# A change to a kernel

A Trainium2 kernel in Tile for eight cores. Each change is traced through the code before it is run; then its result is given, and at the end why.

## The inputs

From the reference program:

~~~python
kernel_name = 'mk_vit_tower_cls_d1_tok_img256_r4_7a7680'
~~~

The reference program's inputs, by name, type and shape, before any split over the cores:

~~~text
x: bfloat16 [8, 64, 64, 64]
cls_tok: bfloat16 [1, 1, 64]
L0_tok_conv1_w: bfloat16 [16, 64]
L0_tok_conv1_b: bfloat16 [16]
L0_tok_bn_gamma: bfloat16 [16]
L0_tok_bn_beta: bfloat16 [16]
L0_tok_bn_mean: bfloat16 [16]
L0_tok_bn_var: bfloat16 [16]
L0_tok_conv2_w: bfloat16 [9, 16]
L0_tok_conv2_b: bfloat16 [9]
L0_attn_W_Q: bfloat16 [64, 64]
L0_attn_W_K: bfloat16 [64, 64]
L0_attn_W_V: bfloat16 [64, 64]
L0_ffn_attention_mask: bfloat16 [8, 1, 1, 1024]
L0_ffn_wr: bfloat16 [64, 1]
L0_ffn_br: bfloat16 [1]
L0_ffn_w1: bfloat16 [64, 256]
L0_ffn_b1: bfloat16 [256]
L0_ffn_w2: bfloat16 [256, 64]
L0_ffn_b2: bfloat16 [64]
~~~

## The kernel

This version passes the check below. Parts that the changes do not touch are left out, as marked.

~~~python
import numpy as np
import ml_dtypes
from concourse import bass, mybir
from concourse.libnrt import (
    get_dma_mask_from_physical,
    logical_to_physical_core_id,
    PhysicalAddress,
)
BF = mybir.dt.bfloat16
F32 = mybir.dt.float32
ACT = mybir.ActivationFunctionType
ALU = mybir.AluOpType
AX = mybir.AxisListType
bf16 = ml_dtypes.bfloat16
GAMMA = 0.96875
EPS = 1e-5
KSEL = 2047
T = 16
ROUNDS = 4
C0 = (-6.25, -4.5, -3.0, -2.0, -1.25, -0.75, -0.375, -0.125, 0.125, 0.375, 0.75, 1.25, 2.0, 3.0, 4.5, 6.25)
def input_shard_spec():
    return {"x": (("core_a", "core_b", "hbm"), None, None, None)}
# ... lines 23 to 34 left out
    def expand(tab, f, signed):
        v = tab * f
        out = np.empty((64, 4096))
        out[0::2] = v * (sgn[0] if signed else 1.0)
        out[1::2] = v * (sgn[1] if signed else 1.0)
        o5 = out.reshape(64, 4, 2, 512)
        return np.concatenate([o5[:, :, 0].reshape(64, 2048), o5[:, :, 1].reshape(64, 2048)], axis=0)
# ... lines 42 to 46 left out
    idn = np.eye(128)
# ... lines 48 to 69 left out
    rsel = np.zeros((128, 128))
# ... lines 71 to 78 left out
    first = [idn, rsel, sel.reshape(128, 128), mg, mhh]
    rest = [shm, shp, cblk, cdup, tri, ones, blk]
    return np.concatenate(first, axis=1).astype(bf16), np.concatenate(rest, axis=1).astype(bf16)
PE, DV, AC, PO = "PE", "DV", "AC", "PO"
NBANKS = 7
CKEYS = ("wrow", "cp0", "cp1", "cp2", "cp3")
VAR = {}
for nm in ("pk001 pk101 pk111 pk121 pk201 pk211 pk221 pk200 pk301 pk311 pk321 pk300 pk302 Q0 Q1 Q2 Q3 sT10 sT11 sT12").split():
    VAR[nm] = "P"
def var(name):
    return VAR.get(name, "D" if name[0] in "pt" else "")
PRIO = {}
class Plan:
    def __init__(self):
        self.ops = []
    def op(self, name, eng, cost, fn, r=(), w=(), bank=None, tail=0.0, mode=0):
        self.ops.append(
            dict(name=name, eng=eng, cost=cost, fn=fn, r=list(r), w=[name] + list(w) + ([bank] if bank else []), bank=bank, tail=tail, mode=mode)
        )
# ... lines 98 to 114 left out
        def lat(p, o):
            if p["eng"] == PE:
                return 0.0 if o["eng"] == PE else 0.2
            return 0.15
# ... lines 119 to 122 left out
        def rank(o):
            stack = [o]
            while stack:
                a = stack[-1]
                todo = [c for c in a["succ"] if c["i"] not in prios]
                if todo:
                    stack.extend(todo)
                    continue
                stack.pop()
                prios[a["i"]] = a["cost"] + max([a["tail"]] + [lat(a, c) + prios[c["i"]] for c in a["succ"]])
            return prios[o["i"]]
# ... lines 134 to 189 left out
def kernel(tc, ins, outs):
# ... lines 191 to 205 left out
    scal_c = np.concatenate(
        [
            (np.array(C0)[rep_] + 8.25)[:, None],
            np.tile(width[:-1], (128, 1)),
            np.tile(width[1:] - width[:-1], (128, 1)),
# ... lines 211 to 218 left out
    d_ca = nc.inline_tensor(ca_np, name="ca")
    d_cb = nc.inline_tensor(cb_np, name="cb")
    d_smf = nc.inline_tensor(smallf, name="smf")
    import contextlib
    with contextlib.ExitStack() as es:
        P = es.enter_context(tc.tile_pool(name="main", bufs=1))
        PR = es.enter_context(tc.tile_pool(name="rot", bufs=3))
        PSA = es.enter_context(tc.psum_pool(name="psa", bufs=7))
        PSC = es.enter_context(tc.psum_pool(name="psc", bufs=1))
        def bankA(name, shape=(128, 512), dt=F32):
            return PSA.tile(list(shape), dt, tag="A", name=name)
        bankB = bankA
        def bankC(name, shape=(128, 512), dt=F32):
            return PSC.tile(list(shape), dt, tag="C", name=name)
        recv = P.tile([128, 4, 8, 2, 256], BF, name="recv")
        recvc = P.tile([1, 8, 64], BF, name="recvc")
        x = ins["x"]
        nc.scalar.preload_act_table_set("natural_log_exp_and_others")
        xc = P.tile([128, 32, 64], BF, name="xc", tag="xc")
        ca = P.tile([128, ca_np.shape[1]], BF, name="ca")
        cb_ = P.tile([128, cb_np.shape[1]], BF, name="cb_")
        w1raw = P.tile([16, 64], BF, name="w1raw")
        vecs = P.tile([16, 5], BF, name="vecs")
        w2raw = P.tile([9, 16], BF, name="w2raw")
        b2k = P.tile([128, 9], BF, name="b2k")
        smf = P.tile([128, nsmall], F32, name="smf")
        wall = P.tile([64, 192], BF, name="wall")
        wf1 = P.tile([64, 256], BF, name="wf1")
        wf2 = P.tile([128, 2, 64], BF, name="wf2")
        tabs = P.tile([128, 4, 4, 512], BF, name="tabs", tag="t16")
        c0b = P.tile([128, 1], BF, name="c0b")
        wr = P.tile([64, 1], BF, name="wr")
        br = P.tile([128, 1], BF, name="br")
        b1f = P.tile([128, 2], BF, name="b1f")
        b2rep = P.tile([128, 64], BF, name="b2rep")
# ... lines 254 to 286 left out
        idn = ca[:, 0:128]
        rsel = ca[0:16, 128:256]
# ... lines 289 to 299 left out
        E_ = mybir.EngineType
        es2 = contextlib.ExitStack()
        es2.enter_context(tc.manual_schedule(engines={E_.PE, E_.DVE, E_.Activation, E_.Pool}))
        zw = P.tile([128, 512], BF, name="zw")
# ... lines 304 to 307 left out
        epst = P.tile([128, 1], F32, name="epst")
        nc.vector.memset(epst[:], EPS)
        w1pad = P.tile([128, 4, 144], BF, name="w1pad")
        nc.vector.memset(w1pad[:], 0.0)
        y = P.tile([128, 8, 66], BF, name="y")
        nc.vector.memset(y[:, :, 0:1], 0.0)
        nc.vector.memset(y[:, :, 65:66], 0.0)
        xt = P.tile([128, 32, 66], BF, name="xt")
        nc.vector.memset(xt[:, :, 0:1], 0.0)
        nc.vector.memset(xt[:, :, 65:66], 0.0)
        w1d = P.tile([16, 64, 2], BF, name="w1d")
# ... lines 319 to 321 left out
        wblk = P.tile([128, 5, 128], BF, name="wblk")
        nc.vector.memset(wblk[:], 0.0)
        w1f = P.tile([128, 2, 256], BF, name="w1f")
        nc.vector.memset(w1f[:], 0.0)
        wrb = P.tile([128, 2], BF, name="wrb")
        nc.vector.memset(wrb[:], 0.0)
        wgt = P.tile([128, 33], F32, name="wgt")
        nc.vector.memset(wgt[:, 32:33], -3.0e38)
        wrg = P.tile([128, 640], BF, name="wrg")
# ... lines 331 to 339 left out
        def conv1(g4):
            nc.tensor.matmul(
                yp[:],
                lhsT=w1pad[:].rearrange("p a b -> p (a b)")[:, 128 * g4 : 128 * g4 + 128],
                rhs=xc[:, 8 * g4 : 8 * g4 + 8].rearrange("p a b -> p (a b)"),
                start=(g4 == 0),
                stop=(g4 == 3),
            )
        def xtrans(rg):
            xp = (bankB if rg < 2 else bankA)("xp%d" % rg)
            for r in range(8):
                for k in range(2):
                    nc.tensor.matmul(
                        xp[64 * k : 64 * k + 64, 64 * r : 64 * r + 64],
                        lhsT=xc[:, 8 * rg + r],
                        rhs=sel[:, k],
                        start=True,
                        stop=True,
                    )
            o = xt[:, :, 1:65].rearrange("p c (a r) -> p r c a", a=2)[:, 8 * rg : 8 * rg + 8]
            i_ = xp[:].rearrange("p (r c a) -> p r c a", c=32, a=2)
            for a in range(2):
                (nc.scalar.copy if a else nc.vector.tensor_copy)(o[:, :, :, a], i_[:, :, :, a])
        xtrans(0)
        xtrans(1)
        conv1(0)
        conv1(1)
        pv = bankB("pv", [128, 5])
        nc.tensor.matmul(pv[:], lhsT=rsel, rhs=vecs[:], start=True, stop=True)
        conv1(2)
        conv1(3)
        p2 = bankB("p2", [128, 9])
        w2rep = P.tile([9, 8, 16], BF, name="w2rep")
        nc.vector.tensor_copy(w2rep[:], w2raw[:].unsqueeze(1).to_broadcast([9, 8, 16]))
        nc.tensor.matmul(p2[:], lhsT=w2rep[:].rearrange("p a b -> p (a b)"), rhs=idn[0:9, 0:9], start=True, stop=True)
        vec = P.tile([128, 5], F32, name="vec")
        nc.vector.tensor_copy(vec[:], pv[:])
        bsc = P.tile([128, 2], F32, name="bsc")
        nc.scalar.activation(bsc[:, 0:1], vec[:, 0:1], ACT.Ln, bias=epst[:])
# ... lines 379 to 385 left out
        w2blk = P.tile([128, 3, 8, 3], BF, name="w2blk")
# ... lines 387 to 398 left out
        wd = P.tile([128, 3, 3, 64], BF, name="wd")
# ... lines 400 to 416 left out
        step0 = P.tile([128, 1], F32, name="step0")
        off = P.tile([128, 1], F32, name="off")
        brmoff = P.tile([128, 1], F32, name="brmoff")
        scal = P.tile([128, nscal], F32, name="scal")
# ... lines 421 to 424 left out
        S = [P.tile([128, 4, 64], BF, name="S%d" % b) for b in range(4)]
        cin = [P.tile([128, 64], BF, name="cin%d" % b) for b in range(4)]
        for b in range(1, 4):
            nc.gpsimd.memset(cin[b][64:128], 0.0)
        hT = P.tile([128, 2048], BF, name="hT")
        hn = P.tile([128, 2048], BF, name="hn")
        QK = [P.tile([128, 2048], BF, name="Q"), P.tile([128, 2048], BF, name="K")]
        Q, K = QK
        V = P.tile([128, 16, 128], BF, name="V")
        ktok = P.tile([128, 16, 128], BF, name="ktok")
        sT = P.tile([128, 16, 2, 128], BF, name="sT")
        h1T = P.tile([128, 2048], BF, name="h1T")
        z = P.tile([128, 2048], BF, name="z")
        A = P.tile([128, 4, 2, 4, 64], BF, name="A")
        urow = P.tile([128, 513], F32, name="urow")
        nc.gpsimd.memset(urow[:, 512:513], -3.0e38)
        G = P.tile([128, 2, 2, 4, 4, 128], BF, name="G", tag="t16")
        O = P.tile([128, 4, 2, 4, 64], BF, name="O", tag="xc")
        oc = P.tile([1, 64], BF, name="oc")
        mw = P.tile([128, 33], F32, name="mw")
        wful = P.tile([128, 33], F32, name="wful")
        b1 = P.tile([128, 2], F32, name="b1")
        bk = {}
        tl = {}
        def bank(key, shape=(128, 512), dt=F32):
            if key not in bk:
                bk[key] = (bankC if key in CKEYS else bankA)(key, shape, dt)
            return bk[key]
        def tmp(key, shape, dt=BF, tag=None):
            if key not in tl:
                tl[key] = P.tile(list(shape), dt, name=key, **({"tag": tag} if tag else {}))
            return tl[key]
        def zj(t, b, j):
            return t[:, 512 * b : 512 * b + 512].rearrange("p (q j) -> p j q", j=4)[:, j]
        def copy_of(name):
            return nc.vector.tensor_copy if var(name) == "D" else nc.scalar.copy
        pl = Plan()
        MODE = {"pw": 1, "pf": 1, "opC": 3, "sp": 3, "ap": 0, "fp": 0, "ys": 0, "cp": 0, "pc": 0, "pyc": 0, "cc": 0, "cv": 0, "cq": 0, "cd": 0, "ca": 0}
        def pe_op(name, cost, fn, bank, r=(), w=()):
            pl.op(name, PE, cost, fn, r=r, w=w, bank=bank, mode=MODE.get(name.rstrip("_0123"), 2))
        mm = nc.tensor.matmul
        def mm2(out, lhsT, rhs, **kw):
            for dd in range(2):
                rs = slice(64 * dd, 64 * dd + 64)
                mm(out[rs], lhsT=lhsT[:, rs], rhs=rhs, **kw)
        def f():
            mm(bank("pw")[:, 0:192], lhsT=cdup, rhs=wall[:], start=True, stop=True)
        pe_op("pw_", 0.1, f, "pw")
        for half in range(2):
            rs = slice(64 * half, 64 * half + 64)
            def f(rs=rs):
                nc.scalar.copy(wblk[rs, 0:5:2, rs], bank("pw")[rs, 0:192].rearrange("p (a c) -> p a c", a=3))
            pl.op("wb%d" % half, AC, 0.21, f, r=["pw"], w=["wblk"])
            def f(rs=rs):
                o = wblk[rs, 1:4:2, rs].rearrange("p a (i two) -> p a i two", two=2)
                i_ = bank("pw")[rs, 0:128].rearrange("p (a i two) -> p a i two", a=2, two=2)
                nc.vector.tensor_copy(o[:, :, :, 0], i_[:, :, :, 1])
                nc.vector.tensor_copy(o[:, :, :, 1], i_[:, :, :, 0])
            pl.op("wc%d" % half, DV, 0.26, f, r=["pw"], w=["wblk"])
        def f():
            pf = bank("pf")
            mm(pf[:, 0:256], lhsT=cdup, rhs=wf1[:], start=True, stop=True)
            mm(pf[:, 256:257], lhsT=cdup, rhs=wr[:], start=True, stop=True)
            mm(pf[:, 257:258], lhsT=wr[:].to_broadcast([64, 128]), rhs=wr[:], start=True, stop=True)
        pe_op("pf_", 0.2, f, "pf", r=["hT0"])
        def f():
            for half in range(2):
                rs = slice(64 * half, 64 * half + 64)
                nc.vector.tensor_copy(wrb[rs, half : half + 1], bank("pf")[rs, 256:257])
            nc.vector.tensor_scalar(step0[:], bank("pf")[:, 257:258], 1e-30, None, ALU.max)
        pl.op("wrb", DV, 0.2, f, r=["pf"])
        def f():
            g = wrg[:].rearrange("p (b c) -> p b c", b=4)
            for k in range(2):
                rs = slice(64 * k, 64 * k + 64)
                nc.vector.tensor_copy(
                    g[rs, :, 16 * k : 16 * k + 16], bank("pf")[rs, 256:257].unsqueeze(1).to_broadcast([64, 4, 16])
                )
        pl.op("wrg", DV, 0.27, f, r=["pf"])
        for half in range(2):
            def f(half=half):
                rs = slice(64 * half, 64 * half + 64)
                nc.scalar.copy(w1f[rs, half], bank("pf")[rs, 0:256])
            pl.op("w1f%d" % half, AC, 0.27, f, r=["pf"], w=["w1f"])
        def f():
            nc.scalar.activation(step0[:], step0[:], ACT.Ln)
            nc.scalar.activation(step0[:], step0[:], ACT.Exp, scale=0.5)
        pl.op("step0", AC, 0.33, f, r=["wrb"])
        def f():
            nc.vector.tensor_scalar(off[:], step0[:], 8.25, None, ALU.mult)
            nc.vector.tensor_scalar(scal[:], scal_k, step0[:], None, ALU.mult)
            nc.vector.tensor_tensor(brmoff[:], br[:], off[:], ALU.subtract)
        pl.op("off", DV, 0.3, f, r=["step0"])
        def col(name, n=1, dt=F32):
            return tmp("cls_" + name, [128, n], dt)
        def cls_ln(src, key, n):
            def f():
                mm(bank("cc" + n, (128, 1))[:], lhsT=cblk, rhs=src, start=True, stop=True)
            pe_op("cc_" + n, 0.07, f, "cc" + n, r=[key])
            def f():
                nc.scalar.activation(col("sq" + n, 1, BF)[:], bank("cc" + n)[:], ACT.Square)
            pl.op("csq" + n, AC, 0.15, f, r=["cc" + n])
            def f():
                mm(bank("cv" + n, (128, 1))[:], lhsT=blk, rhs=col("sq" + n)[:], start=True, stop=True)
            pe_op("cv_" + n, 0.07, f, "cv" + n, r=["csq" + n])
            def f():
                nc.scalar.activation(col("sd" + n)[:], bank("cv" + n)[:], ACT.Ln, bias=epst[:])
                nc.scalar.activation(col("sd" + n)[:], col("sd" + n)[:], ACT.Exp, scale=-0.5)
            pl.op("csd" + n, AC, 0.4, f, r=["cv" + n])
            def f():
                nc.vector.tensor_mul(col("z" + n, 1, BF)[:], src, col("sd" + n)[:])
# ... lines 536 to 538 left out
        def f():
            nc.scalar.copy(col("c0", 1, BF)[:], c0b[:])
# ... lines 541 to 543 left out
        def f():
            q = bank("cq", (128, 131))
            for i, wi in enumerate((0, 2, 4)):
                mm(q[:, i : i + 1], lhsT=wblk[:, wi], rhs=col("z1")[:], start=True, stop=True)
            mm(q[:, 3:131], lhsT=col("z1")[:].to_broadcast([128, 128]), rhs=wblk[:, 4], start=True, stop=True)
        pe_op("cq_", 0.25, f, "cq", r=["cz1", "wblk"])
        def f():
            nc.vector.tensor_copy(col("qkv", 3)[:], bank("cq")[:, 0:3])
        pl.op("cqkv", DV, 0.07, f, r=["cq"])
        def f():
            nc.vector.tensor_scalar(cin[0][:], bank("cq")[:, 3:67], col("qkv")[:, 1:2], a64, ALU.mult, ALU.mult)
        pl.op("cin0", DV, 0.19, f, r=["cq", "cqkv"])
        def f():
            nc.vector.tensor_mul(col("qk", 1, BF)[:], col("qkv")[:, 0:1], col("qkv")[:, 1:2])
        pl.op("cqk", DV, 0.08, f, r=["cqkv"])
        def f():
            mm(bank("cd", (128, 1))[:], lhsT=blk, rhs=col("qk")[:], start=True, stop=True)
        pe_op("cd_", 0.07, f, "cd", r=["cqk"])
        def f():
            nc.vector.tensor_scalar(col("dot")[:], bank("cd")[:], col("qkv")[:, 2:3], 64.0, ALU.mult, ALU.mult)
            nc.vector.tensor_add(col("h1", 1, BF)[:], col("dot")[:], c0b[:])
# ... lines 565 to 568 left out
        def f():
            a = bank("ca", (128, 129))
            mm(a[:, 0:128], lhsT=col("h1")[:].to_broadcast([128, 128]), rhs=idn, start=True, stop=False)
            mm(a[:, 0:128], lhsT=z_c[:].to_broadcast([128, 128]), rhs=cblk, start=False, stop=False)
            mm(a[:, 128:129], lhsT=wrg[:, 0:128], rhs=z_c[:], start=False, stop=True)
        pe_op("ca_", 0.15, f, "ca", r=["cz2", "wrg"])
        ac = P.tile([1, 64], F32, name="ac")
        def f():
            nc.vector.tensor_scalar(urow[0:16, 512:513], bank("ca")[0:16, 128:129], off[0:16, :], None, ALU.add)
            nc.vector.tensor_copy(wgt[0:1, 32:33], urow[0:1, 512:513])
            nc.vector.tensor_copy(ac[:], bank("ca")[0:1, 0:64])
            nc.gpsimd.tensor_copy(recvc[:, 0], ac[:])
        pl.op("ucls", DV, 0.3, f, r=["ca", "off"], w=["ac"])
        ALLK = [(dj, di) for dj in range(3) for di in (0, 2, 1)]
        def block(b):
            B = str(b)
# ... lines 585 to 589 left out
                def f(dj=dj, di=di, nm=nm):
                    src = xt[:, 8 * b : 8 * b + 8, di : di + 64]
                    eng = nc.gpsimd if var(nm) == "P" else nc.vector
                    eng.tensor_tensor(
                        tmp(nm, [128, 8, 64], tag="pk%d%d%d" % (b % 3, dj, di))[:], src, wd[:, di, dj].unsqueeze(1).to_broadcast([128, 8, 64]), ALU.mult
                    )
                pl.op(nm, *((PO, 1.107) if var(nm) == "P" else (DV, 0.335)), f, r=["hq0%d%d" % (dj, di)] if b == 3 else [])
                def f(dj=dj, nm=nm):
                    mm2(
                        bank("hp" + B)[:],
                        lhsT=shift[dj],
                        rhs=tl[nm][:].rearrange("p a b -> p (a b)"),
                        start=(cnt[0] == 0),
                        stop=(cnt[0] == 8),
                    )
                    cnt[0] += 1
                pe_op("hq%d%d%d" % (b, dj, di), 0.262, f, "hp" + B, r=[nm])
            def f():
                copy_of("hT" + B)(hT[:, cb], bank("hp" + B)[:])
            pl.op("hT" + B, *((DV, 0.602) if var("hT" + B) == "D" else (AC, 0.478)), f, r=["hp" + B])
            def rstd(src, key, n):
                sq, sd, lv = (tmp(a + n + B, [128, 512], F32 if a == "lv" else BF, tag=a + n + str(b % 2)) for a in ("sq", "sd", "lv"))
                def f():
                    mm2(bank("lnc" + n + B)[:], lhsT=cblk, rhs=src[:, cb], start=True, stop=True)
                pe_op("lnc_" + n + B, 0.27, f, "lnc" + n + B, r=[key])
                def f():
                    src = bank("lnc" + n + B)[:]
                    if var("sq" + n + B) == "D":
                        nc.vector.tensor_tensor(sq[:], src, src, ALU.mult)
                    else:
                        nc.scalar.activation(sq[:], src, ACT.Square)
                pl.op("sq" + n + B, *((DV, 0.602) if var("sq" + n + B) == "D" else (AC, 0.478)), f, r=["lnc" + n + B] + ([f"lnv_{n}{b - 2}"] if b > 1 else []))
                def f():
                    mm2(bank("lnv" + n + B)[:], lhsT=blk, rhs=sq[:], start=True, stop=True)
                pe_op("lnv_" + n + B, 0.27, f, "lnv" + n + B, r=["sq" + n + B])
                def f():
                    nc.scalar.activation(lv[:], bank("lnv" + n + B)[:], ACT.Ln, bias=epst[:])
                pl.op("lv" + n + B, AC, 0.571, f, r=["lnv" + n + B] + ([f"sd{n}{b - 2}"] if b > 1 else []))
                def f():
                    nc.scalar.activation(sd[:], lv[:], ACT.Exp, scale=-0.5)
                pl.op("sd" + n + B, AC, 0.52, f, r=["lv" + n + B] + ([("hn%d" if n == "1" else "z%d") % (b - 2)] if b > 1 else []))
                return sd
            sd1 = rstd(hT, "hT" + B, "1")
            def f():
                nc.vector.tensor_tensor(hn[:, cb], hT[:, cb], sd1[:], ALU.mult)
            pl.op("hn" + B, DV, 0.335, f, r=["sd1" + B])
            for which in (1, 0):
                X = "QK"[which] + B
# ... lines 638 to 640 left out
                    def f(which=which, s=s, nm=nm):
                        mm2(bank("qp" + nm)[:], lhsT=wblk[:, 2 * which + s], rhs=hn[:, cb], start=True, stop=True)
# ... lines 643 to 645 left out
                        def f(nm=nm):
                            nc.scalar.copy(tmp("r" + nm, [128, 512])[:], bank("qp" + nm)[:])
                        pl.op("r" + nm, AC, 0.478, f, r=[src_key])
                        src_key = "r" + nm
                    def f(which=which, s=s, nm=nm, v=v):
                        src = bank("qp" + nm) if v == "D" else tl["r" + nm]
                        (nc.gpsimd if v == "P" else nc.vector).tensor_tensor(
                            tmp(nm, [128, 512], tag=nm.replace(B, str(b % 2)) if s == 0 else None)[:], src[:], tabs[:, b, 2 * which + s], ALU.mult
                        )
                    pl.op(nm, *{"D": (DV, 0.602), "A": (DV, 0.335), "P": (PO, 1.105)}[v], f, r=[src_key] + (["QK"[which] + str(b - 2)] if b > 1 else []))
                onp = var(X) == "P"
                def f(which=which, X=X, onp=onp):
                    (nc.gpsimd if onp else nc.vector).tensor_add(QK[which][:, cb], tl["t%s0" % X][:], tl["t%s1" % X][:])
                pl.op(X, *((PO, 1.105) if onp else (DV, 0.335)), f, r=["t%s0" % X, "t%s1" % X])
            def f():
                for i in range(4):
                    cs = slice((i0 + i) * 128, (i0 + i) * 128 + 128)
                    mm2(bank("vp" + B)[:, 128 * i : 128 * i + 128], lhsT=hn[:, cs], rhs=wblk[:, 4], start=True, stop=True)
            pe_op("vp_" + B, 0.27, f, "vp" + B, r=["hn" + B, "wblk"])
            def f():
                copy_of("V" + B)(V[:, i0 : i0 + 4].rearrange("p a b -> p (a b)"), bank("vp" + B)[:])
            pl.op("V" + B, *((DV, 0.602) if var("V" + B) == "D" else (AC, 0.478)), f, r=["vp" + B])
            def f():
                for i in range(4):
                    cs = slice((i0 + i) * 128, (i0 + i) * 128 + 128)
                    mm2(bank("kp" + B)[:, 128 * i : 128 * i + 128], lhsT=K[:, cs], rhs=idn, start=True, stop=True)
            pe_op("kp_" + B, 0.28, f, "kp" + B, r=["K" + B])
            def f():
                copy_of("kt" + B)(ktok[:, i0 : i0 + 4].rearrange("p a b -> p (a b)"), bank("kp" + B)[:])
            pl.op("kt" + B, *((DV, 0.602) if var("kt" + B) == "D" else (AC, 0.478)), f, r=["kp" + B])
            def f():
                bank("sp0" + B)
            pe_op("sp_0" + B, 0.01, f, "sp0" + B, r=["K" + B, "Q" + B])
            def f():
                sps = [bank("sp%d" % h + B) for h in range(2)]
                for i in range(4):
                    c0 = (i0 + i) * 128
                    for part in range(2):
                        for half in range(2):
                            rs = slice(64 * half, 64 * half + 64)
                            mm(
                                sps[half][64 * part : 64 * part + 64, 128 * i : 128 * i + 128],
                                lhsT=K[rs, c0 + 64 * part : c0 + 64 * part + 64],
                                rhs=Q[rs, c0 : c0 + 128],
                                start=True,
                                stop=True,
                            )
# ... lines 693 to 698 left out
                    def f(nm=nm):
                        nc.scalar.copy(tmp("sr" + nm, [128, 512])[:], bank("sp" + nm)[:])
                    pl.op("sr" + nm, AC, 0.478, f, r=src_keys)
                    src_keys = ["sr" + nm]
                def f(half=half, nm=nm, onp=onp):
                    src = tl["sr" + nm] if onp else bank("sp" + nm)
                    (nc.gpsimd if onp else nc.vector).tensor_tensor(
                        sT[:, i0 : i0 + 4, half],
                        src[:].rearrange("p (i n) -> p i n", n=128),
                        tri.unsqueeze(1).to_broadcast([128, 4, 128]),
                        ALU.mult,
                    )
                pl.op("sT" + nm, *((PO, 1.107) if onp else (DV, 0.602)), f, r=src_keys)
            def f():
                up = bank("up" + B)
                for dd in range(2):
                    rs = slice(64 * dd, 64 * dd + 64)
                    mm(
                        up[rs, 0 : 320 - 64 * dd].rearrange("p (n v) -> p n v", v=64),
                        lhsT=idn[:, 0:64],
                        rhs=cin[b][:].unsqueeze(1).to_broadcast([128, 5 - dd, 64]),
                        start=True,
                        stop=False,
                    )
                for c in range(8):
                    half, i = c // 4, c % 4
                    for dd in range(2):
                        lo_, hi = (min(4, c + 1), 5) if dd == 0 else (max(0, c - 3), 4)
                        if lo_ == hi:
                            continue
                        mm(
                            up[64 * dd : 64 * dd + 64, 64 * lo_ : 64 * hi].rearrange("p (n v) -> p n v", v=64),
                            lhsT=ktok[:, i0 + i, 64 * half : 64 * half + 64],
                            rhs=V[:, i0 + i, 64 * half : 64 * half + 64].unsqueeze(1).to_broadcast([128, hi - lo_, 64]),
                            start=False,
                            stop=(c == 7 if dd == 0 else c == 6),
                        )
            pe_op("up_" + B, 0.9, f, "up" + B, r=["kt" + B, "V" + B, "cin" + B])
            if b < 3:
                def f():
                    nc.scalar.activation(cin[b + 1][0:64], bank("up" + B)[0:64, 256:320], ACT.Copy, scale=a1k[0:64])
                pl.op("cin%d" % (b + 1), AC, 0.2, f, r=["up" + B])
            def f():
                copy_of("S" + B)(S[b][:].rearrange("p a b -> p (a b)"), bank("up" + B)[:, 0:256])
            pl.op("S" + B, *((DV, 0.335) if var("S" + B) == "D" else (AC, 0.264)), f, r=["up" + B])
            def f():
                for half in range(2):
                    rs = slice(64 * half, 64 * half + 64)
                    mm(bank("op" + B)[rs, :], lhsT=idn[:, rs], rhs=hT[:, cb], start=True, stop=False)
            pe_op("opA" + B, 0.27, f, "op" + B, r=["hT" + B])
            def f():
                for i in range(4):
                    cs = slice(128 * i, 128 * i + 128)
                    for half in range(2):
                        rs = slice(64 * half, 64 * half + 64)
                        mm(bank("op" + B)[rs, cs], lhsT=V[:, i0 + i, rs], rhs=sT[:, i0 + i, half], start=False, stop=False)
            pe_op("opB" + B, 0.28, f, "op" + B, r=["sT0" + B, "sT1" + B, "V" + B, "opA" + B])
            def f():
                for i in range(4):
                    cs = slice(128 * i, 128 * i + 128)
                    gs = slice((i0 + i) * 128, (i0 + i) * 128 + 128)
                    for half in range(2):
                        rs = slice(64 * half, 64 * half + 64)
                        mm(bank("op" + B)[rs, cs], lhsT=S[b][rs, i], rhs=Q[rs, gs], start=False, stop=(i == 3))
            pe_op("opC" + B, 0.3, f, "op" + B, r=["S" + B, "Q" + B, "opB" + B])
            def f():
                copy_of("h1T" + B)(h1T[:, cb], bank("op" + B)[:])
            pl.op("h1T" + B, *((DV, 0.602) if var("h1T" + B) == "D" else (AC, 0.478)), f, r=["op" + B])
            sd2 = rstd(h1T, "h1T" + B, "2")
            def f():
                nc.vector.tensor_tensor(z[:, cb], h1T[:, cb], sd2[:], ALU.mult)
            pl.op("z" + B, DV, 0.335, f, r=["sd2" + B])
            def f():
                mm2(bank("wrow")[:], lhsT=wrg[:, 128 * b : 128 * b + 128], rhs=z[:, cb], start=(b == 0), stop=(b == 3))
            pe_op("wrow_" + B, 0.28, f, "wrow", r=["z" + B, "wrg"] + (["wrow_%d" % (b - 1)] if b else []))
            def f():
                wp = bank("wp" + B, (128, 8))
                for j in range(4):
                    mm2(wp[:, 2 * j : 2 * j + 2], lhsT=zj(z, b, j), rhs=wrb[:], start=True, stop=True)
            pe_op("wp_" + B, 0.15, f, "wp" + B, r=["z" + B, "wrb"])
            def f():
                nc.vector.tensor_scalar(wgt[:, 8 * b : 8 * b + 8], bank("wp" + B)[:], off[:], None, ALU.add)
            pl.op("wgt" + B, DV, 0.14, f, r=["wp" + B, "off"], w=["wgt"])
            def f():
                for j in range(4):
                    o_ = bank("ap" + B)[:, 128 * j : 128 * j + 128]
                    mm(o_, lhsT=zj(h1T, b, j), rhs=idn, start=True, stop=False)
                    mm(o_, lhsT=zj(z, b, j), rhs=cblk, start=False, stop=True)
            pe_op("ap_" + B, 0.54, f, "ap" + B, r=["z" + B])
            def f():
                copy_of("A" + B)(
                    A[:, b].rearrange("p k j w -> p j k w"),
                    bank("ap" + B)[:].rearrange("p (j k w) -> p j k w", k=2, w=64),
                )
            pl.op("A" + B, *((DV, 0.602) if var("A" + B) == "D" else (AC, 0.478)), f, r=["ap" + B])
        for b in range(4):
            block(b)
        def f():
            nc.scalar.activation(urow[:, 0:512], bank("wrow")[:], ACT.Identity, bias=off[:])
        pl.op("urow", AC, 0.571, f, r=["wrow", "off"])
        def f():
            nc.gpsimd.tensor_scalar(wful[:], wgt[:], brmoff[:], None, ALU.add)
        pl.op("wful", PO, 0.34, f, r=["wgt", "ucls", "off"])
        sd = P.tile([128, 2 * nsd], F32, name="sdt")
        sv = {"E": None, "lo": None, "acc": None}
        def count(r):
            def f():
                cm = PR.tile([128, 513], BF, tag="cm", name="cm")
                cnt = tmp("cnt%d" % r, [128, 1], F32)
                if r == 0:
                    nc.vector.tensor_scalar(cm[:], urow[:], D0, None, ALU.is_ge, ALU.add, accum_out=cnt[:])
                else:
                    nc.vector.scalar_tensor_tensor(
                        cm[:], urow[:], sv["acc"], sv["E"].to_broadcast([128, 513]), ALU.subtract, ALU.is_ge, accum_out=cnt[:]
                    )
            pl.op("cnt%d" % r, DV, 0.85, f, r=["urow", "ucls", "off"] if r == 0 else ["gate%d" % (r - 1)])
            def f():
                mm(
                    bank("cp%d" % r, (128, T))[:],
                    lhsT=tl["cnt%d" % r][:].to_broadcast([128, 128]),
                    rhs=oneh,
                    start=True,
                    stop=True,
                )
            pe_op("cp_%d" % r, 0.17, f, "cp%d" % r, r=["cnt%d" % r, "urow"] + (["gate%d" % (r - 1)] if r else []))
        def gated(cp, row, name):
            ge = PR.tile([128, T], F32, tag="ge", name="ge")
            a = tmp(name, [128, 1], F32)
            nc.vector.scalar_tensor_tensor(ge[:], cp[:], float(KSEL), row, ALU.is_ge, ALU.mult, accum_out=a[:])
            return a[:]
        count(0)
        def f():
            wid = gated(bk["cp0"], dwid, "wid")
            sv["acc"] = gated(bk["cp0"], dlo, "acc0")
            nc.vector.scalar_tensor_tensor(sd[:], sd_k, wid, sd0, ALU.mult, ALU.add)
            sv["E"] = sd[:, 0:1]
        pl.op("gate0", DV, 0.6, f, r=["cp0"])
        for r in range(1, ROUNDS):
            count(r)
            def f(r=r):
                if sv["lo"] is None:
                    sv["lo"] = sv["acc"]
                else:
                    l2 = tmp("lo_%d" % r, [128, 1], F32)
                    nc.vector.tensor_add(l2[:], sv["lo"], sv["acc"])
                    sv["lo"] = l2[:]
                if r < nsd:
                    e2 = tmp("E_%d" % r, [128, 1], F32)
                    nc.vector.tensor_add(e2[:], sv["lo"], sd[:, r : r + 1])
                    sv["E"] = e2[:]
            pl.op("step%d" % r, DV, 0.14, f, r=["cnt%d" % r])
            def f(r=r):
                sv["acc"] = gated(bk["cp%d" % r], sd[:, nsd + r - 1 : nsd + r].to_broadcast([128, T]), "acc%d" % r)
            pl.op("gate%d" % r, DV, 0.2, f, r=["cp%d" % r, "step%d" % r])
        def f():
            mk = P.tile([128, 33], F32, name="mk")
            nc.vector.scalar_tensor_tensor(
                mk[:], wgt[:], sv["acc"], sv["lo"].to_broadcast([128, 33]), ALU.subtract, ALU.is_ge
            )
            nc.vector.tensor_mul(mw[:], mk[:], wful[:])
        pl.op("mw", DV, 0.35, f, r=["gate%d" % (ROUNDS - 1), "wful"])
        def f():
            nc.scalar.copy(b1[:], b1f[:])
        pl.op("b1", AC, 0.1, f, r=["sd20"])
        fps = []
        SD2 = ["sd2%d" % b for b in range(4)]
        LOADT = 1.28
        for b in range(4):
            for half in range(2):
                for hh in range(2):
                    nm = "%d%d%d" % (b, half, hh)
                    def f(b=b, half=half, hh=hh, nm=nm):
                        mm(
                            bank("fp" + nm)[:],
                            lhsT=w1f[:, half, 128 * hh : 128 * hh + 128],
                            rhs=z[:, 512 * b : 512 * b + 512],
                            start=True,
                            stop=True,
                        )
                    fps.append("G" + nm)
                    pe_op("fp_" + nm, 0.27, f, "fp" + nm, r=["z%d" % b, "w1f"] + ([fps[-4]] if len(fps) > 3 else []))
                    def f(b=b, half=half, hh=hh, nm=nm):
                        nc.scalar.activation(
                            G[:, hh, half, b].rearrange("p j q -> p q j"),
                            bank("fp" + nm)[:].rearrange("p (q j) -> p q j", j=4),
                            ACT.Gelu_apprx_tanh,
                            bias=b1[:, hh : hh + 1],
                        )
                    first = b == 0 and half == 0 and hh == 0
                    pl.op(
                        "G" + nm,
                        AC,
                        0.575 + (LOADT if first else 0.0),
                        f,
                        r=["fp" + nm, "b1", "urow"] + SD2 + ([] if first else ["G000"]) + (["A3"] if first else []),
                        w=["G%d" % b],
                    )
            def f(b=b):
                y2 = bank("y%d" % b)
                mm(
                    y2[:].rearrange("p (a b) -> p a b", b=64),
                    lhsT=blk,
                    rhs=b2rep[:].unsqueeze(1).to_broadcast([128, 8, 64]),
                    start=True,
                    stop=False,
                )
                for half in range(2):
                    for j in range(4):
                        o_ = y2[:, 256 * half + 64 * j : 256 * half + 64 * j + 64]
                        mm(o_, lhsT=G[:, 0, half, b, j], rhs=wf2[:, 0], start=False, stop=False)
                        mm(o_, lhsT=G[:, 1, half, b, j], rhs=wf2[:, 1], start=False, stop=(half == 1 and j == 3))
            pe_op("ys%d" % b, 0.9, f, "y%d" % b, r=["G%d" % b])
        def f():
            for hh in range(2):
                mm(
                    bank("pc", (128, 2))[:, hh : hh + 1],
                    lhsT=w1f[:, 0, 128 * hh : 128 * hh + 128],
                    rhs=z_c[:],
                    start=True,
                    stop=True,
                )
        pe_op("pc_", 0.15, f, "pc", r=["cz2", "w1f"])
        gc = P.tile([128, 2], BF, name="gc")
        def f():
            for hh in range(2):
                nc.scalar.activation(gc[:, hh : hh + 1], bank("pc")[:, hh : hh + 1], ACT.Gelu_apprx_tanh, bias=b1[:, hh : hh + 1])
        pl.op("gc", AC, 0.3, f, r=["pc", "G000"])
        def f():
            for hh in range(2):
                mm(bank("pyc", (128, 64))[:], lhsT=gc[:, hh : hh + 1].to_broadcast([128, 128]), rhs=wf2[:, hh], start=(hh == 0), stop=(hh == 1))
        pe_op("pyc_", 0.15, f, "pyc", r=["gc"])
        yc = P.tile([1, 64], F32, name="yc")
        def f():
            nc.vector.tensor_tensor(yc[:], bank("pyc")[0:1], b2rep[0:1], ALU.add)
            nc.vector.scalar_tensor_tensor(oc[:], yc[:], mw[0:1, 32:33], ac[:], ALU.mult, ALU.add)
        pl.op("oc", DV, 0.4, f, r=["pyc", "mw", "ac"], tail=4.0)
        PIECES = [(0, 0, 1), (0, 1, 2), (1, 0, 2), (2, 0, 2), (3, 0, 2)]
        left = 16.0
        for b, k0, k1 in PIECES:
            nk = k1 - k0
            def f(b=b, k0=k0, k1=k1, nk=nk):
                y4 = tmp("y4_%d%d" % (b, k0), [128, nk, 4, 64])
                nc.vector.tensor_tensor(
                    y4[:],
                    bank("y%d" % b)[:].rearrange("p (k j w) -> p k j w", k=2, w=64)[:, k0:k1],
                    mw[:, 8 * b : 8 * b + 8]
                    .rearrange("p (j k) -> p k j", k=2)[:, k0:k1]
                    .unsqueeze(3)
                    .to_broadcast([128, nk, 4, 64]),
                    ALU.mult,
                )
                nc.vector.tensor_tensor(O[:, b, k0:k1], y4[:], A[:, b, k0:k1], ALU.add)
            pl.op("O%d%d" % (b, k0), DV, 0.55 if nk == 1 else 0.95, f, r=["y%d" % b, "mw", "A%d" % b], tail=left)
            left -= 1.45 * nk
        for o in pl.order():
            o["fn"]()
        es2.close()
        def rows(r0, r1, b, k):
            lo_ = 1 + 1024 * b + 512 * k
            return out[r0:r1, lo_ : lo_ + 512, :].rearrange("r (q j) w -> q r (j w)", j=4)
        NP = len(PIECES)
        shared = [recv[:, b] for b in range(4)] + [recvc[:]]
        with tc.collective(replica_groups=[list(range(8))], shared_outs=shared, sems=NP) as cc:
            for arm in tc.SwitchCoreId([mybir.EngineType.Pool, mybir.EngineType.SP], n=256):
# ... lines 963 to 966 left out
                if rank == 0:
                    cc.wait_entry_barrier(synchronizes=[])
                    tot = sum(bin(m).count("1") for m in masks[1:])
                    for n, (b, k0, k1) in enumerate(PIECES):
                        for k in range(k0, k1):
                            nc.sync.dma_start(
                                out=rows(0, 1, b, k)[:, 0], in_=O[:, b, k].rearrange("p j w -> p (j w)")
                            )
                        last = n == NP - 1
                        if last:
                            nc.sync.dma_start(out=out[0, 0:1, :], in_=oc[:])
                        acq = [recv[:, b, :, k] for k in range(k0, k1)] + ([recvc[:]] if last else [])
                        cc.wait_inc(cc.sems[n], tot + (7 if last else 0), acquire=acq)
                        for k in range(k0, k1):
                            nc.sync.dma_start(out=rows(1, 8, b, k), in_=recv[:, b, 1:8, k])
                    nc.sync.dma_start(out=out[1:8, 0, :].unsqueeze(0), in_=recvc[:, 1:8])
                else:
                    pa = PhysicalAddress.from_phys(phys[0])
                    for n, (b, k0, k1) in enumerate(PIECES):
                        cc.remote_dma(
                            recv[:, b, rank, k0:k1].rearrange("p k x -> p (k x)"),
                            O[:, b, k0:k1].rearrange("p k j w -> p (k j w)"),
                            remote_sem=cc.sems[n],
# ... lines 990 to 998 left out
~~~

## The check

Each version is built for the chip and then run in the instruction-level simulator with its race detector on. The run must end, and the outputs must be finite and agree with the reference within bounds. A version can fail by a data race, a semaphore race, a deadlock, NaN or inf, wrong values, a read of memory that it has not written, or a refusal by the build. The simulator fills memory that was never written with NaN and refuses most reads of bytes that still belong to an earlier tile. Tile gives a tile its slot at its first write; tiles of one tag take their slots in the order in which the code first writes them, while other ready work may be reordered; a deadlock over slots is found when the kernel is built.

## Change 1, to the kernel above

~~~diff
--- before.py
+++ after.py
@@ -362,10 +362,10 @@
                 (nc.scalar.copy if a else nc.vector.tensor_copy)(o[:, :, :, a], i_[:, :, :, a])
         xtrans(0)
         xtrans(1)
+        pv = bankB("pv", [128, 5])
+        nc.tensor.matmul(pv[:], lhsT=rsel, rhs=vecs[:], start=True, stop=True)
         conv1(0)
         conv1(1)
-        pv = bankB("pv", [128, 5])
-        nc.tensor.matmul(pv[:], lhsT=rsel, rhs=vecs[:], start=True, stop=True)
         conv1(2)
         conv1(3)
         p2 = bankB("p2", [128, 9])
@@ -459,7 +459,7 @@
         def copy_of(name):
             return nc.vector.tensor_copy if var(name) == "D" else nc.scalar.copy
         pl = Plan()
-        MODE = {"pw": 1, "pf": 1, "opC": 3, "sp": 3, "ap": 0, "fp": 0, "ys": 0, "cp": 0, "pc": 0, "pyc": 0, "cc": 0, "cv": 0, "cq": 0, "cd": 0, "ca": 0}
+        MODE = {"pw": 1, "pf": 1, "opC": 3, "sp": 3, "ap": 0, "fp": 0, "ys": 0, "yb": 0, "cp": 0, "pc": 0, "pyc": 0, "cc": 0, "cv": 0, "cq": 0, "cd": 0, "ca": 0}
         def pe_op(name, cost, fn, bank, r=(), w=()):
             pl.op(name, PE, cost, fn, r=r, w=w, bank=bank, mode=MODE.get(name.rstrip("_0123"), 2))
         mm = nc.tensor.matmul
@@ -733,7 +733,7 @@
                             start=False,
                             stop=(c == 7 if dd == 0 else c == 6),
                         )
-            pe_op("up_" + B, 0.9, f, "up" + B, r=["kt" + B, "V" + B, "cin" + B])
+            pe_op("up_" + B, 0.78, f, "up" + B, r=["kt" + B, "V" + B, "cin" + B])
             if b < 3:
                 def f():
                     nc.scalar.activation(cin[b + 1][0:64], bank("up" + B)[0:64, 256:320], ACT.Copy, scale=a1k[0:64])
@@ -742,17 +742,12 @@
                 copy_of("S" + B)(S[b][:].rearrange("p a b -> p (a b)"), bank("up" + B)[:, 0:256])
             pl.op("S" + B, *((DV, 0.335) if var("S" + B) == "D" else (AC, 0.264)), f, r=["up" + B])
             def f():
-                for half in range(2):
-                    rs = slice(64 * half, 64 * half + 64)
-                    mm(bank("op" + B)[rs, :], lhsT=idn[:, rs], rhs=hT[:, cb], start=True, stop=False)
-            pe_op("opA" + B, 0.27, f, "op" + B, r=["hT" + B])
-            def f():
                 for i in range(4):
                     cs = slice(128 * i, 128 * i + 128)
                     for half in range(2):
                         rs = slice(64 * half, 64 * half + 64)
-                        mm(bank("op" + B)[rs, cs], lhsT=V[:, i0 + i, rs], rhs=sT[:, i0 + i, half], start=False, stop=False)
-            pe_op("opB" + B, 0.28, f, "op" + B, r=["sT0" + B, "sT1" + B, "V" + B, "opA" + B])
+                        mm(bank("op" + B)[rs, cs], lhsT=V[:, i0 + i, rs], rhs=sT[:, i0 + i, half], start=(i == 0), stop=False)
+            pe_op("opB" + B, 0.28, f, "op" + B, r=["sT0" + B, "sT1" + B, "V" + B])
             def f():
                 for i in range(4):
                     cs = slice(128 * i, 128 * i + 128)
@@ -762,8 +757,8 @@
                         mm(bank("op" + B)[rs, cs], lhsT=S[b][rs, i], rhs=Q[rs, gs], start=False, stop=(i == 3))
             pe_op("opC" + B, 0.3, f, "op" + B, r=["S" + B, "Q" + B, "opB" + B])
             def f():
-                copy_of("h1T" + B)(h1T[:, cb], bank("op" + B)[:])
-            pl.op("h1T" + B, *((DV, 0.602) if var("h1T" + B) == "D" else (AC, 0.478)), f, r=["op" + B])
+                nc.vector.tensor_tensor(h1T[:, cb], bank("op" + B)[:], hT[:, cb], ALU.add)
+            pl.op("h1T" + B, DV, 0.602, f, r=["op" + B, "hT" + B])
             sd2 = rstd(h1T, "h1T" + B, "2")
             def f():
                 nc.vector.tensor_tensor(z[:, cb], h1T[:, cb], sd2[:], ALU.mult)
@@ -787,7 +782,7 @@
             pe_op("ap_" + B, 0.54, f, "ap" + B, r=["z" + B])
             def f():
                 copy_of("A" + B)(
-                    A[:, b].rearrange("p k j w -> p j k w"),
+                    (O if b < 2 else A)[:, b].rearrange("p k j w -> p j k w"),
                     bank("ap" + B)[:].rearrange("p (j k w) -> p j k w", k=2, w=64),
                 )
             pl.op("A" + B, *((DV, 0.602) if var("A" + B) == "D" else (AC, 0.478)), f, r=["ap" + B])
@@ -811,7 +806,7 @@
                     nc.vector.scalar_tensor_tensor(
                         cm[:], urow[:], sv["acc"], sv["E"].to_broadcast([128, 513]), ALU.subtract, ALU.is_ge, accum_out=cnt[:]
                     )
-            pl.op("cnt%d" % r, DV, 0.85, f, r=["urow", "ucls", "off"] if r == 0 else ["gate%d" % (r - 1)])
+            pl.op("cnt%d" % r, DV, 0.72, f, r=["urow", "ucls", "off"] if r == 0 else ["gate%d" % (r - 1)])
             def f():
                 mm(
                     bank("cp%d" % r, (128, T))[:],
@@ -832,7 +827,7 @@
             sv["acc"] = gated(bk["cp0"], dlo, "acc0")
             nc.vector.scalar_tensor_tensor(sd[:], sd_k, wid, sd0, ALU.mult, ALU.add)
             sv["E"] = sd[:, 0:1]
-        pl.op("gate0", DV, 0.6, f, r=["cp0"])
+        pl.op("gate0", DV, 0.38, f, r=["cp0"])
         for r in range(1, ROUNDS):
             count(r)
             def f(r=r):
@@ -849,14 +844,16 @@
             pl.op("step%d" % r, DV, 0.14, f, r=["cnt%d" % r])
             def f(r=r):
                 sv["acc"] = gated(bk["cp%d" % r], sd[:, nsd + r - 1 : nsd + r].to_broadcast([128, T]), "acc%d" % r)
-            pl.op("gate%d" % r, DV, 0.2, f, r=["cp%d" % r, "step%d" % r])
-        def f():
-            mk = P.tile([128, 33], F32, name="mk")
+            pl.op("gate%d" % r, DV, 0.1, f, r=["cp%d" % r, "step%d" % r])
+        mk = P.tile([128, 33], F32, name="mk")
+        def f():
             nc.vector.scalar_tensor_tensor(
                 mk[:], wgt[:], sv["acc"], sv["lo"].to_broadcast([128, 33]), ALU.subtract, ALU.is_ge
             )
+        pl.op("mk", DV, 0.165, f, r=["gate%d" % (ROUNDS - 1), "wful"])
+        def f():
             nc.vector.tensor_mul(mw[:], mk[:], wful[:])
-        pl.op("mw", DV, 0.35, f, r=["gate%d" % (ROUNDS - 1), "wful"])
+        pl.op("mw", DV, 0.11, f, r=["mk"])
         def f():
             nc.scalar.copy(b1[:], b1f[:])
         pl.op("b1", AC, 0.1, f, r=["sd20"])
@@ -876,7 +873,7 @@
                             stop=True,
                         )
                     fps.append("G" + nm)
-                    pe_op("fp_" + nm, 0.27, f, "fp" + nm, r=["z%d" % b, "w1f"] + ([fps[-4]] if len(fps) > 3 else []))
+                    pe_op("fp_" + nm, 0.35, f, "fp" + nm, r=["z%d" % b, "w1f"] + ([fps[-4]] if len(fps) > 3 else []))
                     def f(b=b, half=half, hh=hh, nm=nm):
                         nc.scalar.activation(
                             G[:, hh, half, b].rearrange("p j q -> p q j"),
@@ -890,24 +887,26 @@
                         AC,
                         0.575 + (LOADT if first else 0.0),
                         f,
-                        r=["fp" + nm, "b1", "urow"] + SD2 + ([] if first else ["G000"]) + (["A3"] if first else []),
-                        w=["G%d" % b],
+                        r=["fp" + nm, "b1", "urow"] + SD2 + ([] if first else ["G000"]),
+                        w=["G%d%d" % (b, half)],
                     )
             def f(b=b):
-                y2 = bank("y%d" % b)
                 mm(
-                    y2[:].rearrange("p (a b) -> p a b", b=64),
+                    bank("y%d" % b)[:].rearrange("p (a b) -> p a b", b=64),
                     lhsT=blk,
                     rhs=b2rep[:].unsqueeze(1).to_broadcast([128, 8, 64]),
                     start=True,
                     stop=False,
                 )
-                for half in range(2):
+            pe_op("yb%d" % b, 0.3, f, "y%d" % b, r=["ap_%d" % b])
+            for half in range(2):
+                def f(b=b, half=half):
+                    y2 = bank("y%d" % b)
                     for j in range(4):
                         o_ = y2[:, 256 * half + 64 * j : 256 * half + 64 * j + 64]
                         mm(o_, lhsT=G[:, 0, half, b, j], rhs=wf2[:, 0], start=False, stop=False)
                         mm(o_, lhsT=G[:, 1, half, b, j], rhs=wf2[:, 1], start=False, stop=(half == 1 and j == 3))
-            pe_op("ys%d" % b, 0.9, f, "y%d" % b, r=["G%d" % b])
+                pe_op("ys%d%d" % (b, half), 0.4, f, "y%d" % b, r=["G%d%d" % (b, half), "yb%d" % b])
         def f():
             for hh in range(2):
                 mm(
@@ -931,24 +930,40 @@
         def f():
             nc.vector.tensor_tensor(yc[:], bank("pyc")[0:1], b2rep[0:1], ALU.add)
             nc.vector.scalar_tensor_tensor(oc[:], yc[:], mw[0:1, 32:33], ac[:], ALU.mult, ALU.add)
-        pl.op("oc", DV, 0.4, f, r=["pyc", "mw", "ac"], tail=4.0)
-        PIECES = [(0, 0, 1), (0, 1, 2), (1, 0, 2), (2, 0, 2), (3, 0, 2)]
+        pl.op("oc", DV, 0.4, f, r=["pyc", "mw", "ac"], tail=3.4)
+        PIECES = [(0, 0, 1), (0, 1, 2), (1, 0, 1), (1, 1, 2), (2, 0, 2), (3, 0, 2)]
+        def per_token(t, b, k0, k1):
+            return (
+                t[:, 8 * b : 8 * b + 8]
+                .rearrange("p (j k) -> p k j", k=2)[:, k0:k1]
+                .unsqueeze(3)
+                .to_broadcast([128, k1 - k0, 4, 64])
+            )
         left = 16.0
         for b, k0, k1 in PIECES:
             nk = k1 - k0
-            def f(b=b, k0=k0, k1=k1, nk=nk):
-                y4 = tmp("y4_%d%d" % (b, k0), [128, nk, 4, 64])
+            nm = "%d%d" % (b, k0)
+            early = b < 2
+            ysrc = ["y%d" % b, "ys%d0" % b] if early and k1 == 1 else ["y%d" % b]
+            def f(b=b, k0=k0, k1=k1, nm=nm, nk=nk, early=early):
                 nc.vector.tensor_tensor(
-                    y4[:],
+                    tmp("y4_" + nm, [128, nk, 4, 64])[:],
                     bank("y%d" % b)[:].rearrange("p (k j w) -> p k j w", k=2, w=64)[:, k0:k1],
-                    mw[:, 8 * b : 8 * b + 8]
-                    .rearrange("p (j k) -> p k j", k=2)[:, k0:k1]
-                    .unsqueeze(3)
-                    .to_broadcast([128, nk, 4, 64]),
+                    per_token(wful if early else mw, b, k0, k1),
                     ALU.mult,
                 )
-                nc.vector.tensor_tensor(O[:, b, k0:k1], y4[:], A[:, b, k0:k1], ALU.add)
-            pl.op("O%d%d" % (b, k0), DV, 0.55 if nk == 1 else 0.95, f, r=["y%d" % b, "mw", "A%d" % b], tail=left)
+            pl.op("yw" + nm, DV, 0.335 * nk - (0.07 if nk == 2 else 0), f, r=ysrc + ["wful" if early else "mw"])
+            if early:
+                def f(b=b, k0=k0, k1=k1, nm=nm, nk=nk):
+                    nc.vector.tensor_tensor(tmp("yB_" + nm, [128, nk, 4, 64])[:], tl["y4_" + nm][:], O[:, b, k0:k1], ALU.add)
+                pl.op("B" + nm, DV, 0.2, f, r=["yw" + nm, "A%d" % b])
+                def f(b=b, k0=k0, k1=k1, nm=nm):
+                    nc.vector.copy_predicated(O[:, b, k0:k1], per_token(mk[:].bitcast(mybir.dt.uint32), b, k0, k1), tl["yB_" + nm][:])
+                pl.op("O" + nm, DV, 0.33, f, r=["B" + nm, "mk"], tail=left)
+            else:
+                def f(b=b, k0=k0, k1=k1, nm=nm):
+                    nc.vector.tensor_tensor(O[:, b, k0:k1], tl["y4_" + nm][:], A[:, b, k0:k1], ALU.add)
+                pl.op("O" + nm, DV, 0.335, f, r=["yw" + nm, "A%d" % b], tail=left)
             left -= 1.45 * nk
         for o in pl.order():
             o["fn"]()
@@ -967,11 +982,16 @@
                 if rank == 0:
                     cc.wait_entry_barrier(synchronizes=[])
                     tot = sum(bin(m).count("1") for m in masks[1:])
-                    for n, (b, k0, k1) in enumerate(PIECES):
+                    def own(b, k0, k1):
                         for k in range(k0, k1):
                             nc.sync.dma_start(
                                 out=rows(0, 1, b, k)[:, 0], in_=O[:, b, k].rearrange("p j w -> p (j w)")
                             )
+                    own(*PIECES[0])
+                    own(*PIECES[1])
+                    for n, (b, k0, k1) in enumerate(PIECES):
+                        if n > 1:
+                            own(b, k0, k1)
                         last = n == NP - 1
                         if last:
                             nc.sync.dma_start(out=out[0, 0:1, :], in_=oc[:])
~~~

### Trace

1. Hunks in order.
 - `pv` (tag A) and its matmul move ahead of `conv1(0)`.
 - `MODE` gains `"yb": 0`; costs of `up_`, `cnt`, `gate`, `fp_` change.
 - `opA` goes; `opB` gets `start=(i == 0)`; `h1T` becomes a VectorE add of bank `op` and `hT`.
 - `A0`, `A1` copies now land in `O` (tag `xc`).
 - `mk` moves out and gets its own op; `mw` follows it.
 - `G` keys become per half; G000 loses `A3`; `ys` splits into `yb`, `ys?0`, `ys?1`, all on bank `y?`.
 - `PIECES` grows from 5 to 6; `O` for b<2 is formed by `yw`, `B` and `copy_predicated`.
 - Rank 0 stores its own first two pieces before the first `wait_inc`.

2. `pv`. It needs `rsel` (in `ca`) and `vecs`, both loaded by DMA before this point, so PE only waits. Does a tag A slot get stolen from `yp`? `pv` has its own bank, and `conv1` accumulates into `yp` with start at g4=0 and stop at 3, none of it through `pv`. First writes simply swap, and `vec` still reads `pv` afterwards. Closed.

3. PSUM bits in bank `op0`. Trip i=0, half=0: `start=True` on partitions 0-63, columns 0-127; as the Trainium skill's PSUM page states, this clears the bits of the whole 2 KiB bank on the two quadrants written. i=0, half=1 does the same for partitions 64-127. i=1 (columns 128-255) has start False with bits clear, so it overwrites and sets them; i=3 fills 384-511 likewise. No later start in the bank clears anything, since `opC` uses `start=False` and finds every bit set by `opB`, on which it depends. Every column is written before it is read. The residual lost with `opA` is restored by `nc.vector.tensor_tensor(h1T[:, cb], bank("op" + B)[:], hT[:, cb], ALU.add)`: one PSUM operand, one SBUF, bf16 SBUF output, with `r=["op" + B, "hT" + B]`. Legal and equal in value.

4. `O` as home of A0 and A1. `xc` is 32·64·2 = 4096 B; `O` is 4·2·4·64·2 = 4096 B, one slot. The printed readers of `xc` are `conv1` and `xtrans`, traced before the plan; plan convolutions read `xt`. The first write of `O` moves from the end to `A0`, and takes the slot after `xc` is released. `A[:, 0:2]` is now unwritten; is it read? `A[:, b, k0:k1]` is read only in the `else` branch, b = 2 and 3, whose copies still write `A`. Closed.

5. Values for b<2. Before: y·(mk·wful)+A, with the product rounded to bf16. Now `y4` = y·wful, `yB` = y4 + O (which holds A), then `yB` replaces O where mk is nonzero. mk is 1.0 or 0.0; as uint32 that is 0x3f800000 or 0. Kept tokens get the same rounding, dropped tokens keep A. Order: `B00` depends on `yw00` and `A0`; `O00` on `B00` and `mk`. `B00` reads `O` before `O00` overwrites it, both on VectorE, and the access tracking puts the wait there.

6. Shapes. `per_token(mk..., 0, 0, 1)` takes columns 0:8, rearranges to [128,2,4], keeps [128,1,4], broadcasts to [128,1,4,64]; `O[:, 0, 0:1]` and `yB_00` match. For (2,0,2) `mw` columns 16:24 give [128,2,4,64]. The predicate is an integer type of 4 bytes, the data bf16; both SBUF inputs start at partition 0, so the quadrant mismatch described on the VectorE page does not arise. The skill does not give the predicate's permitted dtypes; nothing printed contradicts the operand.

7. `mk` before use. It is written by the `mk` op, after `gate3` and `wful`; `mw` reads it under `r=["mk"]`. The early `yw` uses `wful`, listed in its `r`. `oc` still takes `mw[0:1, 32:33]`. Each is written first.

8. Split `ys`. `yb0` starts bank `y0` over all 512 columns; `ys00` adds to columns 0-255, `ys01` to 256-511, both after `yb0`, with `stop` on the last. `ys00` needs key `G00`, written by G000 and G001, the two hh trips of half 0; `ys01` needs G010 and G011. Names such as `G00` do not collide with the three-digit op names. Could `yw00` read while `ys01` writes the same bank? Tile serializes same-bank accesses of two engines, and `yw00` also lists `y0`, the bank key that `ys01` writes too, so it follows the `stop` on the last. No hole.

9. G000 without `A3`. Is `tabs`, which shares tag `t16` with `G`, finished? `SD2` contains sd23, which follows the `op3` path through Q3 and K3, and those follow the last `tabs` reads. The dropped key concerned A3's ACT position only. A later scalar copy is also harmless, because copy is in every table set.

10. Bank pressure. `yb0` may open after `ap_0`, much earlier than before, and hold a slot until `yw01`. Up to three `fp` banks and `pc` can also be open before G000; y0, y1, y2 would make seven. Would block 3 then have no slot for `up3` or `op3`? Emission is chosen by `order`, partly left out, which has `NBANKS = 7` and each op's `bank`; the printed lines cannot settle it. Against the danger, `opA` no longer opens `op` as soon as `hT` exists. This stays open as a possible build deadlock, not a demonstrated one.

11. Pieces and semaphores. `NP = len(PIECES)` = 6, `sems=NP`, and both ranks' loops enumerate the same list. n=0 waits `tot` on sems[0], n=2 acquires `recv[:, 1, :, 0]`, n=5 waits `tot + 7` with `recvc`. Pieces (1,0,1) and (1,1,2) cover both k without overlap. Lines 990-998 are left out, including the sender's tail; the printed parts scale with `n`.

12. `own`. Before the loop: pieces 0 and 1; in the loop `n > 1` gives 2 to 5, so each local piece is stored once. The early stores wait on local `O` only, so no peer is needed for them, and peers send without waiting for rank 0's stores. No cycle.

13. Space: four `yB` tiles of 512 B add 2 KiB; `y4_10` of 1 KiB becomes two of 512 B. Growth is small, and the total cannot be formed from the printed lines.

14. Weighing: no certain fault appears. The riskiest new access is `copy_predicated` onto `O[:, b, k0:k1]`, closed by `r=["B" + nm, "mk"]` together with `"A%d" % b` in `B`. The remaining doubt is the early `yb` slots under `order`, which would show as a deadlock at build. A pass is forecast.

Verdict before the run: it passes the check (chance of passing: 77 in 100).

### Result

The version passed the check.

## Why change 1 passed

A near version was refused by the build:

~~~text
AssertionError: copy_predicated: mask has dtype dt.float32, which must be a 1-, 2- or 4-byte integer dtype (int8, uint8, int16, uint16, int32 or uint32); the engine tests the mask's raw bits, so pass a same-size integer bitcast of a float mask, e.g. mask.bitcast(dt.uint32) (the compiler back end: "Expect argument datatype to be of type" followed by those six)
~~~

From that version to this one:

~~~diff
--- before.py
+++ after.py
@@ -959,5 +959,5 @@
                 pl.op("B" + nm, DV, 0.2, f, r=["yw" + nm, "A%d" % b])
                 def f(b=b, k0=k0, k1=k1, nm=nm):
-                    nc.vector.copy_predicated(O[:, b, k0:k1], per_token(mk, b, k0, k1), tl["yB_" + nm][:])
+                    nc.vector.copy_predicated(O[:, b, k0:k1], per_token(mk[:].bitcast(mybir.dt.uint32), b, k0, k1), tl["yB_" + nm][:])
                 pl.op("O" + nm, DV, 0.33, f, r=["B" + nm, "mk"], tail=left)
             else:
~~~

The place most easily broken is the mask of `copy_predicated` in the early pieces (b < 2). `mk` is allocated `F32` and written by `ALU.is_ge`, so its natural dtype is float. The near version passed `per_token(mk, b, k0, k1)`, and the build refused it: "mask has dtype dt.float32, which must be a 1-, 2- or 4-byte integer dtype". This version passes `mk[:].bitcast(mybir.dt.uint32)`, the only difference between the two. That message supplies the deciding rule, and its reason: the engine tests raw bits.

The bitcast keeps four bytes per element, so `per_token` takes the same columns. The value 1.0 reads as 0x3f800000, nonzero, and 0.0 as 0, so selected tokens take `yB_` and the others keep what `O` holds.

That needs `O` to hold A already. The line `(O if b < 2 else A)[:, b]` puts it there, and the `B` op with `"A%d" % b` in its list reads it before the predicated copy, whose list is `["B" + nm, "mk"]`. For b = 2 and 3 the old `mw` path remains. The pass is a simulator and build result; a run on a chip is not run.

The trace in hindsight. The forecast was right. Step 6 decided the operand: it named the predicate an integer type of 4 bytes, but legality there rested on nothing contradicting it; the message now states the rule. Step 14 credited only the ordering lists, not the bitcast. Step 11 is false in "n=0 waits `tot` on sems[0]": `cc.wait_inc` announces the count, and later accesses to the `acquire=` buffers wait. The byte sums in steps 4 and 13 recount correctly. The pass settles step 10's doubt about early `yb` slots in the build; that step rested on the partly left-out `order`, step 2 on left-out loads and `yp`'s allocation.

To carry over. When a change feeds a comparison result to `copy_predicated`, check that the mask operand has an integer dtype, here by a same-size bitcast, and that the destination already holds the values to be kept.
